# Finer input chunking, first-norm sums taken from the row transform, split PSUM hand-offs in the mode-mixing stage, and a reordered tail schedule

A Trainium2 kernel in raw Bass, reviewed for correctness before it was run.

## The reference

~~~python
import numpy as np
import jax
import jax.numpy as jnp
def _softmax(x, axis=-1):
    return jax.nn.softmax(x, axis=axis)
def _gelu(x):
    return jax.nn.gelu(x, approximate=True)
def _silu(x):
    return jax.nn.silu(x)
def _sigmoid(x):
    return jax.nn.sigmoid(x)
def _layernorm(x, axis=-1, eps=1e-05):
    m = jnp.mean(x, axis=axis, keepdims=True)
    v = jnp.var(x, axis=axis, keepdims=True)
    return (x - m) / jnp.sqrt(v + eps)
def _scatter_add(tgt, idx, src, axis=0):
    return tgt.at[idx].add(src)
def _segment_sum(src, seg, n):
    return jax.ops.segment_sum(src, seg, n)
kernel_name = 'mk_conv_preact_d2_conv_nchw128_r4_6f4025'
def setup_inputs(seed: int=0):
    np.random.seed(seed)
    _w = jnp.asarray
    def _rec_inputs():
        import jax
        import jax.numpy as jnp
        _gk = jax.random.key(seed)
        x = -7.109e-05 + 0.9999 * jax.random.normal(jax.random.fold_in(_gk, 1), (8, 32, 64, 64), jnp.float32)
        return x
    x = _rec_inputs()
    def _L0_conv_setup():
        import jax, jax.numpy as jnp
        import numpy as np
        B, CIN, COUT, NH, M1, M2, H, W = (8, 32, 32, 1, 32, 32, 64, 64)
        HC = COUT // NH
        key = jax.random.key(seed)
        k1, k2, k3 = jax.random.split(key, 3)
        x = jax.random.normal(k1, (B, CIN, H, W), jnp.float32)
        scales = jnp.asarray(0.01 * 2.0 ** np.arange(NH), jnp.float32)
        weight = jax.random.normal(k2, (NH, HC, HC, M1, M2), jnp.float32) * scales[:, None, None, None, None]
        fc_w = jax.random.normal(k3, (COUT, CIN), jnp.float32) * np.float32(np.sqrt(2.0 / (CIN + COUT)))
        fc_b = jnp.zeros((COUT,), jnp.float32)
        return {'x': x, 'weight': weight, 'fc_w': fc_w, 'fc_b': fc_b}
    _L0_conv_all = _L0_conv_setup()
    _L0_conv_in = {k: v for k, v in _L0_conv_all.items() if k in ('weight', 'fc_w', 'fc_b')}
    del _L0_conv_all
    def _L1_conv_setup():
        import jax, jax.numpy as jnp
        from jax import lax
        import numpy as np
        B, CIN, COUT, H, W = (16, 32, 32, 32, 32)
        K_NUM, KH, KW = (16, 3, 3)
        key = jax.random.key(seed)
        k1, k2, k3 = jax.random.split(key, 3)
        x = jax.random.normal(k1, (B, CIN, H, W), dtype=jnp.float32)
        dft_weight = jax.random.normal(k2, (K_NUM, COUT, CIN, KH, KW, 2), dtype=jnp.float32) * 0.1
        ksm_w = jax.random.normal(k3, (K_NUM, CIN), dtype=jnp.float32) * 0.05
        bias = jnp.zeros((COUT,), dtype=jnp.float32)
        fbm_scale = jnp.ones((1, COUT, 1, 1), dtype=jnp.float32)
        return {'x': x, 'dft_weight': dft_weight, 'ksm_w': ksm_w, 'bias': bias, 'fbm_scale': fbm_scale}
    _L1_conv_all = _L1_conv_setup()
    _L1_conv_in = {k: v for k, v in _L1_conv_all.items() if k in ('dft_weight', 'ksm_w', 'bias', 'fbm_scale')}
    del _L1_conv_all
    return {'x': x, 'L0_conv_weight': _L0_conv_in['weight'], 'L0_conv_fc_w': _L0_conv_in['fc_w'], 'L0_conv_fc_b': _L0_conv_in['fc_b'], 'L1_conv_dft_weight': _L1_conv_in['dft_weight'], 'L1_conv_ksm_w': _L1_conv_in['ksm_w'], 'L1_conv_bias': _L1_conv_in['bias'], 'L1_conv_fbm_scale': _L1_conv_in['fbm_scale']}
def reference(x, L0_conv_weight, L0_conv_fc_w, L0_conv_fc_b, L1_conv_dft_weight, L1_conv_ksm_w, L1_conv_bias, L1_conv_fbm_scale):
    import jax
    import jax.numpy as jnp
    def _L0_conv_ref(x, weight, fc_w, fc_b):
        import jax, jax.numpy as jnp
        import numpy as np
        B, CIN, COUT, NH, M1, M2, H, W = (8, 32, 32, 1, 32, 32, 64, 64)
        HC = COUT // NH
        x_ft = jnp.fft.rfftn(x, axes=(-2, -1))
        Wf = x_ft.shape[-1]
        m1, m2 = (min(M1, H), min(M2, Wf))
        w_c = weight[..., :m1, :m2].astype(x_ft.dtype)
        blk = jnp.einsum('bimn,hiomn->bhomn', x_ft[:, :, :m1, :m2], w_c)
        blk = blk.reshape(x.shape[0], NH * HC, m1, m2)
        out_ft = jnp.zeros((x.shape[0], COUT, H, Wf), x_ft.dtype).at[:, :, :m1, :m2].set(blk)
        xr = jnp.fft.irfftn(out_ft, s=(H, W), axes=(-2, -1))
        return jnp.einsum('bchw,oc->bohw', xr, fc_w) + fc_b[None, :, None, None]
    def _L1_conv_ref(x, dft_weight, ksm_w, bias, fbm_scale):
        import jax, jax.numpy as jnp
        from jax import lax
        import numpy as np
        B, CIN, COUT, H, W = (16, 32, 32, 32, 32)
        K_NUM, KH, KW = (16, 3, 3)
        b, cin, h, w = x.shape
        k_num, cout = (dft_weight.shape[0], dft_weight.shape[1])
        pooled = x.mean(axis=(2, 3))
        att = jax.nn.sigmoid(pooled @ ksm_w.T)
        att = jax.nn.softmax(att, axis=1)
        agg = jnp.einsum('bk,koihwc->boihwc', att, dft_weight)
        cw = agg[..., 0] + 1j * agg[..., 1]
        kernels = jnp.fft.ifft2(cw, axes=(-2, -1), norm='ortho').real
        kernels = jnp.clip(kernels, -10.0, 10.0)
        xr = x.reshape(1, b * cin, h, w)
        kr = kernels.reshape(b * cout, cin, KH, KW)
        out = lax.conv_general_dilated(xr, kr, window_strides=(1, 1), padding=[(1, 1), (1, 1)], dimension_numbers=('NCHW', 'OIHW', 'NCHW'), feature_group_count=b)
        out = out.reshape(b, cout, h, w) + bias[None, :, None, None]
        out = out * fbm_scale
        return out
    def _gn(v, G=32, eps=1e-05):
        B_, C_, H_, W_ = v.shape
        g = v.reshape(B_, G, C_ // G, H_, W_)
        m = jnp.mean(g, axis=(2, 3, 4), keepdims=True)
        s = jnp.var(g, axis=(2, 3, 4), keepdims=True)
        return ((g - m) / jnp.sqrt(s + eps)).reshape(v.shape)
    def _ln_c(v, eps=1e-06):
        m = jnp.mean(v, axis=1, keepdims=True)
        s = jnp.var(v, axis=1, keepdims=True)
        return (v - m) / jnp.sqrt(s + eps)
    def _ln_t(v, eps=1e-05):
        m = jnp.mean(v, axis=-1, keepdims=True)
        s = jnp.var(v, axis=-1, keepdims=True)
        return (v - m) / jnp.sqrt(s + eps)
    def _to_tokens(v):
        B_, C_, H_, W_ = v.shape
        return v.reshape(B_, C_, H_ * W_).transpose(0, 2, 1)
    def _from_tokens(t, like):
        B_, C_, H_, W_ = like.shape
        return t.transpose(0, 2, 1).reshape(B_, C_, H_, W_)
    x = x + _L0_conv_ref(_gn(x), L0_conv_weight, L0_conv_fc_w, L0_conv_fc_b)
    x = x + _L1_conv_ref(_gn(x), L1_conv_dft_weight, L1_conv_ksm_w, L1_conv_bias, L1_conv_fbm_scale)
    return x
_drawn_inputs = setup_inputs
def setup_inputs(seed=0):
    import zlib
    import numpy as np
    out = dict(_drawn_inputs(seed))
    spreads = {'L0_conv_fc_b': (0.0, 0.1), 'L1_conv_bias': (0.0, 0.1), 'L1_conv_fbm_scale': (1.0, 0.2)}
    factors = {}
    for name, (base, spread) in spreads.items():
        noise = np.random.default_rng([zlib.crc32(name.encode()), seed]).standard_normal(out[name].shape)
        drawn = base * np.exp(spread * noise) if base else spread * noise
        out[name] = jnp.asarray(drawn.astype(out[name].dtype))
    for name, factor in factors.items():
        out[name] = (out[name] * factor).astype(out[name].dtype)
    return out
~~~

## The kernel before

This version passed the check below.

Parts that the change does not touch are left out, as marked.

~~~python
from contextlib import ExitStack
import numpy as np
import concourse.bass as bass
from concourse import mybir
F32 = mybir.dt.float32
ALU = mybir.AluOpType
ACT = mybir.ActivationFunctionType
AX_X = mybir.AxisListType.X
B, C, H, W = 8, 32, 64, 64
M1 = 32
NPIX = H * W
EPS = 1e-5
K_NUM = 16
CLIP = 10.0
CHUNKS = [4, 8, 8, 8, 4]
FIRST = [sum(CHUNKS[:k]) for k in range(len(CHUNKS))]
SLOTS = 3
WP = W + 2
UB = 16
SIN60 = float(np.sqrt(3.0) / 2)
CONSTS = ["fwd_h", "fwd_cos", "fwd_sin", "fwd_nsin", "inv_re", "inv_im", "inv_w", "mean_c", "eye", "spread"]
MASK4 = 128 * len(CONSTS)
HALF2 = MASK4 + 4
MASKK = HALF2 + 2
NCONST = MASKK + 4
TAP_N = 9 * 32 + 1
P_FC, P_KSM, P_FCB, P_BIAS, P_SCALE = 0, 32, 48, 49, 50
NPARAM = 51
def constants():
# ... lines 30 to 64 left out
    put("mean_c", np.tile(np.eye(32), (4, 4)) / NPIX)
    put("eye", np.tile(np.eye(32), (4, 4)))
# ... lines 67 to 76 left out
def spectral_then_attention_conv(nc, x, w_modes, dft_w, params, scale, consts, out):
    with ExitStack() as ctx:
        def sb(name, n):
            return ctx.enter_context(nc.sbuf_tensor(name, [128, n], F32))
        def sem(name):
            return ctx.enter_context(nc.semaphore(name))
# ... lines 83 to 85 left out
        fold_buf = sb("fold_buf", 8192)
        y_buf = sb("y_buf", B * UB * WP)
        w_buf = sb("w_buf", B * (UB + 1) * WP)
        bd_buf = sb("bd_buf", 4096)
        q_buf = sb("q_buf", 4096)
        sq_trash, att_diag, spread_att = q_buf[:, 0:2048], q_buf[:, 2048:2560], q_buf[:, 2560:3072]
        r_buf = sb("r_buf", 4096)
        taps = sb("taps", 4 * TAP_N)
        conv_w = [sb(f"conv_w{r}", B * 3 * 32) for r in range(2)]
        fc_diag = sb("fc_diag", 128)
        sums1 = sb("sums1", 2 * 4 * 32)
        stat1 = sb("stat1", 8 * 7)
        bconst = sb("bconst", 2)
        kern = sb("kern", 3 * 288 + 32)
        st2 = sb("st2", 160)
        def const(name):
            k = 128 * CONSTS.index(name)
            return cst[:, k:k + 128]
        mask4 = cst[:, MASK4:MASK4 + 4]
        ones2 = cst[:, HALF2:HALF2 + 2]
        eye32 = const("eye")[:, 0:32]
        xh = x_buf[:].rearrange("p (q c w) -> p q c w", q=4, c=C)
# ... lines 108 to 118 left out
        ost = bd_buf[:, 0:2048].rearrange("p (s n) -> p s n", s=2)
        def x_squares(k):
            at = 2048 * (k % 2)
            return q_buf[:, at:at + 4 * W * CHUNKS[k]].rearrange("p (q c w) -> p q c w", q=4, w=W)
        mixed = q_buf[:].rearrange("p (nl b ml g) -> p nl b ml g", nl=8, b=B, ml=8)
        r_modes = r_buf[:].rearrange("p (g o y n) -> p g o y n", g=2, y=2, o=32)
        tap_n = taps[:].rearrange("p (k n) -> p k n", k=4)
        tap = tap_n[:, :, 0:288].rearrange("p k (t i) -> p k t i", t=9)
        cw = [t[:].rearrange("p (b k o) -> p b k o", b=B, k=3) for t in conv_w]
        s1v = sums1[:].rearrange("p (s q c) -> p s q c", s=2, q=4)
        mean1, msq1, var1, std1, rstd1, dc1, tmp1 = (stat1[:, 8 * k:8 * k + 8] for k in range(7))
        part = st2[:, 0:32].rearrange("p (g s b h) -> p g s b h", g=2, s=2, b=4)
        avg = st2[:, 32:48].rearrange("p (g s b) -> p g s b", g=2, s=2)
        names = ["rowsum", "var", "std", "rstd", "pool", "mdiag", "rdiag", "btot", "t", "centred", "const"]
        g2 = {k: st2[:, 48 + 8 * i:56 + 8 * i].rearrange("p (g b) -> p g b", g=2) for i, k in enumerate(names)}
        rd1, rsum = st2[:, 136:137], st2[:, 137:138]
        soft = sb("soft", 2 * 32)
        scale_row = sb("scale_row", 32)
        scale_in = sb("scale_in", 32)
        slot = [ctx.enter_context(nc.psum_tensor(f"slot{i}", [128, 1024], F32)) for i in range(SLOTS)]
        small = ctx.enter_context(nc.psum_tensor("small", [128, 512], F32))
        aggp = ctx.enter_context(nc.psum_tensor("aggp", [128, 512], F32))
# ... lines 141 to 145 left out
        xr_in = [sem(f"xr_in{k}") for k in range(4)]; dft_in = sem("dft_in"); stored = [sem(f"stored{k}") for k in range(2)]
        f1_done = sem("f1_done"); stat_done = sem("stat_done"); f2_done = sem("f2_done")
        mix_done = sem("mix_done"); fc_done = sem("fc_done"); i1_done = sem("i1_done")
        i2_done = sem("i2_done"); sum_done = sem("sum_done"); logits_done = sem("logits_done")
        spread_done = sem("spread_done"); agg_done = sem("agg_done")
        conv_done = sem("conv_done"); bias_done = sem("bias_done")
        sq_ready = sem("sq_ready"); y_ready = sem("y_ready"); std_ready = sem("std_ready")
        mixed_ready = sem("mixed_ready"); r_act = sem("r_act"); t_act = sem("t_act")
        sq2_ready = sem("sq2_ready"); std2_ready = sem("std2_ready"); exp_ready = sem("exp_ready")
        w1_ready = sem("w1_ready"); out_act = sem("out_act")
        fold_ready = sem("fold_ready"); sq_used = sem("sq_used"); sums_ready = sem("sums_ready")
        var_ready = sem("var_ready"); bd_ready = sem("bd_ready"); fcd_ready = sem("fcd_ready")
        r_dve = sem("r_dve"); t_dve = sem("t_dve"); xa_ready = sem("xa_ready"); out_dve = sem("out_dve")
        xb_in = [sem(f"xb_in{b}") for b in range(B)]
        kern_ready = sem("kern_ready")
        var2_ready = sem("var2_ready"); pool_ready = sem("pool_ready"); mdiag_ready = sem("mdiag_ready")
        sigmoid_ready = sem("sigmoid_ready"); num_ready = sem("num_ready"); ksum_ready = sem("ksum_ready")
        bias_ready = sem("bias_ready")
        mixed_dve = sem("mixed_dve")
        att_ready = sem("att_ready"); w0_ready = sem("w0_ready"); pads_ready = sem("pads_ready")
        dve = sem("dve_done")
# ... lines 167 to 174 left out
        for u in users:
            slot_of[u] = len(slot_of) % SLOTS
        slot_of.update({("mix", k): (slot_of["f2", 0], slot_of["f2", 1])[k % 2] for k in range(8)})
        slot_of["f2", 3] = slot_of["f2", 2]
        first = users.index(("fc", 0))
        slot_of.update({u: (slot_of["f2", 2] + n) % SLOTS for n, u in enumerate(users[first:])})
        freed = {"f1": lambda k: [(y_ready, k + 1)],
                 "f2": lambda k: [(bd_ready, 2 * (k + 1))],
                 "mix": lambda k: [(mixed_ready, 4 * (k + 1))] if k < 7 else [(mixed_ready, 30), (mixed_dve, 2)],
                 "fc": lambda k: [(r_act, 2 * (k + 1)), (r_dve, 2 * (k + 1))],
                 "i1": lambda k: [(t_act, k + 1), (t_dve, k + 1)],
                 "i2": lambda k: [(xa_ready, 2 * (k + 1))],
                 "conv": lambda k: [(out_act, k + 1), (out_dve, k + 1)]}
        def take_slot(pe, user):
            before = [u for u in users[:users.index(user)] if slot_of[u] == slot_of[user]]
            if before:
                stage, k = before[-1]
                for s, v in freed[stage](k):
                    pe.wait_ge(s, v)
            return slot[slot_of[user]]
        def mixed_part(k, t, xx):
            ml, nh = divmod(k, 2)
            ps = slot[slot_of["mix", k]][:].rearrange("p (nl x b g) -> p nl x b g", nl=8, x=2, b=B)
            src, dst = 32 * (2 * t + xx), 32 * (2 * t + nh)
            return mixed[dst:dst + 32, :, :, 4 * xx + ml, :], ps[src:src + 32, :, xx]
        def turned(k, half, g):
            dst = r_modes[:, g].rearrange("p o y (nq nl) -> p y nq o nl", nq=4)[:, :, :, :, 2 * k + half]
            c0 = 512 * half + 256 * g
            return dst, slot[slot_of["fc", k]][:, c0:c0 + 256].rearrange("p (y q o) -> p y q o", y=2, q=4)
        def rows(k, half):
            g, c0 = k // 4, 8 * (k % 4) + 4 * half
            dst = t_rows[:, g, :, :, c0:c0 + 4].rearrange("p x h c -> p c x h")
            return dst, slot[slot_of["i1", k]][:, 512 * half:512 * half + 512].rearrange("p (c x h) -> p c x h", c=4, x=2)
        def load_rows(eng, k, b, landed):
            p, q = divmod(b, 4)
            cs = slice(FIRST[k], FIRST[k] + CHUNKS[k])
            eng.dma_start(xh[64 * p:64 * p + 64, q, cs, :], x[b, cs].rearrange("c h w -> h c w")).then_inc(landed, 16)
        def rows_landed(eng, k):
            eng.wait_ge(xh_in[k], 16 * (B if k else B // 2))
            if k == 0:
                eng.wait_ge(xh_pool_in, 16 * (B // 2))
        block = ctx.enter_context(nc.Block())
        @block.sync
        def _(sp):
            sp.dma_start(cst[:, 0:128], consts[:, 0:128]).then_inc(fwd_h_in, 16)
            for k in range(len(CHUNKS)):
                for b in range(4 if k == 0 else 0, B):
                    load_rows(sp, k, b, xh_in[k])
            sp.dma_start(cst[:, 128:NCONST], consts[:, 128:NCONST]).then_inc(cst_in, 16)
            for xx in range(2):
                for mg in range(4):
                    m0 = 8 * mg + 4 * xx
                    sp.dma_start(modes[32 * mg:32 * mg + 32, 32 * xx:32 * xx + 32].rearrange("i o m n -> i o (m n)"),
                                 w_modes[0, :, :, m0:m0 + 4, :].rearrange("i o m n -> i o (m n)")).then_inc(modes_in, 16)
            for j in range(4):
                sp.dma_start(prm[32 * j:32 * j + 32, :], params).then_inc(prm_in, 16)
            sp.dma_start(scale_row[:], scale.partition_broadcast(128)).then_inc(scale_row_in, 16)
            sp.wait_ge(f1_done, 16)
            sp.wait_ge(sums_ready, len(CHUNKS))
            sp.dma_start(dft_sb.rearrange("p (k n) -> p k n", k=4),
                         dft_w.rearrange("(kg kl) o i kh kw z -> (kl o) kg (i kh kw z)", kg=4)).then_inc(dft_in, 16)
            sp.wait_ge(fold_ready, 2 * len(CHUNKS))
            sp.wait_ge(sq_ready, len(CHUNKS))
            for b in (0, 2, 1, 3, 4, 6, 5, 7):
                for j in range(4):
                    sp.dma_start(xr[32 * j:32 * j + 32, b],
                                 x[b].rearrange("c (u j) w -> j c u w", j=4)[j]).then_inc(xr_in[2 * (b // 4) + b % 2], 16)
            for n, b in enumerate((0, 2, 1, 3, 4, 6, 5, 7)):
                sp.wait_ge(xa_ready, 4 * (n // 2 + 1))
                sp.dma_start(xb[0:64, b, 1:UB + 1, 1:W + 1], xa[64:128, b, :, 1:W + 1]).then_inc(xb_in[b], 16)
                sp.dma_start(xb[64:128, b, 0:UB, 1:W + 1], xa[0:64, b, :, 1:W + 1]).then_inc(xb_in[b], 16)
            for b in range(B):
                sp.wait_ge(out_act, b + 1)
                parts = 2 if b == B - 1 else 1
                for n in range(parts):
                    if n == parts - 1:
                        sp.wait_ge(out_dve, b + 1)
                    us = slice(UB // parts * n, UB // parts * (n + 1))
                    for j in range(4):
                        sp.dma_start(out[b].rearrange("c (u j) w -> j c u w", j=4)[j, :, us],
                                     ost[32 * j:32 * j + 32, b % 2].rearrange("c (u w) -> c u w", w=W)[:, us]
                                     ).then_inc(stored[b % 2], 16)
            sp.wait_ge(stored[0], 16 * 4 * (B // 2))
            sp.wait_ge(stored[1], 16 * 4 * (B // 2 + 1))
        @block.gpsimd
        def _(gp):
# ... lines 261 to 272 left out
            steps = 0
            def step(ins):
                nonlocal steps
                steps += 1
                ins.then_inc(pool, 1)
                gp.wait_ge(pool, steps)
            def tt(o, p, q, op):
# ... lines 280 to 306 left out
            scaled(n3(1), n3(1), SIN60)
            tt(n3(3), n3(2), re[:, 0], ALU.add)
            tt(row(1), by_kernel(n3(3)), by_kernel(n3(1)), ALU.subtract)
            tt(row(2), by_kernel(n3(3)), by_kernel(n3(1)), ALU.add)
            nc.gpsimd.memset(tap_n[:, :, 288:289], 3.0).then_inc(taps_ready, 1)
        @block.scalar
        def _(act):
            def copy_y(k):
                act.wait_ge(f1_done, 2 * k + 2)
                act.activation(y_rows[:, :, :, 4 * k:4 * k + 4].rearrange("p e f c -> p c e f"),
                               slot[slot_of["f1", k]][:].rearrange("p (c e f) -> p c e f", c=4, e=2),
                               ACT.Copy).then_inc(y_ready, 1)
            copied = 0
            for k, n in enumerate(CHUNKS):
                rows_landed(act, k)
                if k >= 2:
                    act.wait_ge(sq_used, k - 1)
                act.activation(x_squares(k), xh[:, :, FIRST[k]:FIRST[k] + n, :], ACT.Square).then_inc(sq_ready, 1)
                while 4 * copied < (C if k == len(CHUNKS) - 1 else FIRST[k]):
                    copy_y(copied)
                    copied += 1
            act.wait_ge(var_ready, 1)
            act.activation(std1, var1, ACT.Sqrt).then_inc(std_ready, 1)
            for k in range(8):
                act.wait_ge(mix_done, k + 1)
                for t in range(2 if k < 7 else 1):
                    for xx in range(2):
                        act.activation(*mixed_part(k, t, xx), ACT.Copy).then_inc(mixed_ready, 1)
            for k in range(4):
                act.wait_ge(fc_done, 2 * k + 1)
                for g in range(2):
                    act.activation(*turned(k, 0, g), ACT.Copy).then_inc(r_act, 1)
            def copy_t(k):
                act.wait_ge(i1_done, 2 * k + 1)
                if k == 0:
                    act.wait_ge(taps_ready, 1)
                act.activation(*rows(k, 0), ACT.Copy).then_inc(t_act, 1)
            def squares(k, n):
                g, x, half = k // 4, (k // 2) % 2, k % 2
                act.wait_ge(xa_ready, 2 * k + 2)
                for y in range(2):
                    if n >= 1:
                        act.wait_ge(sq2_ready, 2 * n - 1 + y)
                    act.activation(sq_trash[:, 512 * y:512 * y + 512].rearrange("p (u w) -> p u w", u=8),
                                   xa[:, 4 * g + 2 * y + x, 8 * half:8 * half + 8, 1:W + 1], ACT.Square,
                                   accum_out=part[:, g, 1, 2 * y + x, half:half + 1]).then_inc(sq2_ready, 1)
            def finish_stats(g):
                act.wait_ge(var2_ready, g + 1)
                act.activation(g2["std"][:, g], g2["var"][:, g], ACT.Sqrt).then_inc(std2_ready, 1)
            def softmax(g):
                z = soft[0:K_NUM, 32 * g:32 * g + 32]
                act.wait_ge(logits_done, g + 1)
                act.activation(z[:, 0:4], small[0:K_NUM, 64:68], ACT.Exp, scale=-1.0 / NPIX).then_inc(exp_ready, 1)
                act.wait_ge(sigmoid_ready, g + 1)
                act.activation(z[:, 12:16], z[:, 8:12], ACT.Exp).then_inc(exp_ready, 1)
            def weights(g):
                act.wait_ge(kern_ready, g + 1)
                kt = kern[:, 576:864]
                for i in range(4):
                    for kh in range(3):
                        j = kh + 1
                        act.activation(conv_w[1][32 * j:32 * j + 32, 96 * (4 * g + i):96 * (4 * g + i) + 96],
                                       kt[32 * i:32 * i + 32, 96 * kh:96 * kh + 96], ACT.Copy).then_inc(w1_ready, 1)
            def out_copy(b):
                act.wait_ge(conv_done, 2 * b + 1)
                if b % 4 == 0:
                    act.wait_ge(bias_ready, b // 4 + 1)
                if b >= 2:
                    act.wait_ge(stored[b % 2], 64 * (b // 2))
                act.activation(ost[:, b % 2, 0:512], slot[slot_of["conv", b]][:, 0:512], ACT.Identity,
                               bias=g2["btot"][:, b // 4, b % 4:b % 4 + 1]).then_inc(out_act, 1)
# ... lines 378 to 381 left out
            copy_t(5)
            finish_stats(0)
            copy_t(6)
            softmax(0)
            copy_t(7)
            squares(4, 4)
            squares(5, 5)
            squares(6, 6)
            weights(0)
            squares(7, 7)
            finish_stats(1)
            out_copy(0)
            softmax(1)
            out_copy(1)
            weights(1)
            for b in range(2, B):
                out_copy(b)
        @block.vector
        def _(v):
            done = 0
            def chain(ins):
                nonlocal done
                done += 1
                ins.then_inc(dve, 1)
                v.wait_ge(dve, done)
            for k, n in enumerate(CHUNKS):
                cs = slice(FIRST[k], FIRST[k] + n)
                rows_landed(v, k)
                right, left = xh[:, :, cs, 32:64], xh[:, :, cs, 31::-1]
                for e, op in ((0, ALU.add), (1, ALU.subtract)):
                    nc.vector.tensor_tensor(fold[:, cs, e].rearrange("p c q w -> p q c w"), right, left,
                                            op).then_inc(fold_ready, 1)
                v.wait_ge(fold_ready, 2 * k + 1)
                nc.vector.tensor_reduce(s1v[:, 0, :, cs], fold[:, cs, 0].rearrange("p c q w -> p q c w"), AX_X,
                                        ALU.add).then_inc(sums_ready, 1)
                v.wait_ge(sq_ready, k + 1)
                nc.vector.tensor_reduce(s1v[:, 1, :, cs], x_squares(k), AX_X, ALU.add).then_inc(sq_used, 1)
            v.wait_ge(stat_done, 1)
            sp_ = small[:, 0:16].rearrange("p (s q p2) -> p s p2 q", s=2, q=4)
            nc.vector.tensor_scalar(mean1.rearrange("p (a b) -> p a b", a=2), sp_[:, 0], 1.0 / NPIX, None, ALU.mult)
            chain(nc.vector.tensor_scalar(msq1.rearrange("p (a b) -> p a b", a=2), sp_[:, 1], 1.0 / NPIX, EPS, ALU.mult, ALU.add))
            chain(nc.vector.tensor_tensor(tmp1, mean1, mean1, ALU.mult))
            nc.vector.tensor_tensor(var1, msq1, tmp1, ALU.subtract).then_inc(var_ready, 1)
            v.wait_ge(std_ready, 1)
            chain(nc.vector.reciprocal(rstd1, std1))
            chain(nc.vector.scalar_tensor_tensor(out=dc1, in0=mean1, scalar=float(NPIX), in1=rstd1, op0=ALU.mult, op1=ALU.mult))
            v.wait_ge(bd_zero, 2)
            for n in range(8):
                k, xx = divmod(n, 2)
                v.wait_ge(f2_done, n + 1)
                if k >= 2:
                    v.wait_ge(mix_done, 2 * (k - 1))
                z = slot[slot_of["f2", k]][:, 512 * xx:512 * xx + 512].rearrange("p (r b n) -> p r b n", r=2, b=B)
                for mg in range(4):
# ... lines 436 to 439 left out
                    if n == 0 and mg == 0:
                        chain(ins)
                        dc = bd[0][0:32, 0, 0, :, 0, 0]
                        chain(nc.vector.tensor_tensor(dc, dc, dc1[0:32], ALU.subtract))
                ins.then_inc(bd_ready, 1)
            v.wait_ge(prm_in, 64)
            v.wait_ge(cst_in, 16)
            nc.vector.tensor_tensor(fc_diag[:].rearrange("p (q o) -> p q o", q=4),
                                    prm[:, P_FC:P_FC + 32].unsqueeze(1).broadcast_to([128, 4, 32]),
                                    mask4.unsqueeze(2).broadcast_to([128, 4, 32]),
                                    ALU.mult).then_inc(fcd_ready, 1)
            chain(nc.vector.tensor_tensor(bconst[:, 0:1], prm[:, P_BIAS:P_BIAS + 1], prm[:, P_SCALE:P_SCALE + 1], ALU.mult))
            chain(nc.vector.tensor_tensor(bconst[:, 0:1], bconst[:, 0:1], prm[:, P_FCB:P_FCB + 1], ALU.add))
            v.wait_ge(mix_done, 8)
            for xx in range(2):
                nc.vector.tensor_copy(*mixed_part(7, 1, xx)).then_inc(mixed_dve, 1)
            for k in range(4):
                v.wait_ge(fc_done, 2 * k + 2)
                for g in range(2):
                    nc.vector.tensor_copy(*turned(k, 1, g)).then_inc(r_dve, 1)
            def copy_t(k):
                v.wait_ge(i1_done, 2 * k + 2)
# ... lines 462 to 464 left out
            def add_x(k):
# ... lines 466 to 468 left out
                for y in range(2):
                    b = 4 * g + 2 * y + x
                    us = slice(8 * half, 8 * half + 8)
                    nc.vector.scalar_tensor_tensor(
                        out=xa[:, b, us, 1:W + 1], in0=ps[:, :, y, :], scalar=mean1[:, b:b + 1],
                        in1=xr[:, b, us, :], op0=ALU.subtract, op1=ALU.add,
                        accum_out=part[:, g, 0, 2 * y + x, half:half + 1]).then_inc(xa_ready, 1)
            def bcast(ap, *shape):
                whole = list(ap.shape) + list(shape)
# ... lines 478 to 483 left out
            def variance(g):
# ... lines 485 to 489 left out
                nc.vector.scalar_tensor_tensor(out=g2["var"][:, g], in0=msq, scalar=EPS, in1=g2["t"][:, g],
                                               op0=ALU.add, op1=ALU.subtract).then_inc(var2_ready, 1)
            def pooled(g):
                chain(nc.vector.scalar_tensor_tensor(out=g2["centred"][:, g], in0=avg[:, g, 0], scalar=-float(NPIX // 4),
                                                     in1=g2["rowsum"][:, g], op0=ALU.mult, op1=ALU.add))
                v.wait_ge(std2_ready, g + 1)
                chain(nc.vector.reciprocal(g2["rstd"][:, g], g2["std"][:, g]))
                nc.vector.tensor_tensor(g2["pool"][:, g], g2["centred"][:, g], g2["rstd"][:, g], ALU.mult).then_inc(pool_ready, 1)
                nc.vector.tensor_tensor(g2["mdiag"][:, g], avg[:, g, 0], mask4, ALU.mult).then_inc(mdiag_ready, 1)
                chain(nc.vector.tensor_tensor(g2["rdiag"][:, g], g2["rstd"][:, g], mask4, ALU.mult))
                chain(nc.vector.tensor_reduce(rd1, g2["rdiag"][:, g], AX_X, ALU.add))
# ... lines 501 to 510 left out
            def by_group(g):
                z = soft[0:K_NUM, 32 * g:32 * g + 32]
                v.wait_ge(exp_ready, 2 * g + 2)
                nc.vector.tensor_tensor(z[:, 16:32].rearrange("p (k b) -> p k b", k=4),
                                        z[:, 12:16].unsqueeze(1).broadcast_to([K_NUM, 4, 4]),
                                        cst[0:K_NUM, MASKK:MASKK + 4].unsqueeze(2).broadcast_to([K_NUM, 4, 4]),
                                        ALU.mult).then_inc(num_ready, 1)
            def attention(g):
                v.wait_ge(spread_done, g + 1)
                nc.vector.tensor_tensor(
                    att_diag.rearrange("p (b k o) -> p b k o", b=4, k=4),
                    small[:, 128:144].rearrange("p (k b) -> p b k", k=4).unsqueeze(3).broadcast_to([128, 4, 4, 32]),
                    eye32.unsqueeze(1).unsqueeze(1).broadcast_to([128, 4, 4, 32]), ALU.mult).then_inc(att_ready, 1)
            def kernels(g):
                k0, k1, kt, ks = kern[:, 0:288], kern[:, 288:576], kern[:, 576:864], kern[:, 864:896]
# ... lines 526 to 532 left out
                chain(nc.vector.scalar_tensor_tensor(
                    out=taps_of, in0=k1.rearrange("p (t o) -> p t o", t=9), scalar=-CLIP,
                    in1=scale_in[:].unsqueeze(1).broadcast_to([128, 9, 32]), op0=ALU.max, op1=ALU.mult))
                nc.vector.tensor_tensor(kt[:, 128:160], kt[:, 128:160], eye32, ALU.add).then_inc(kern_ready, 1)
                v.wait_ge(kern_ready, g + 1)
                for i in range(4):
                    for kh in range(3):
                        at = 96 * (4 * g + i)
                        nc.vector.tensor_copy(conv_w[0][32 * kh:32 * kh + 32, at:at + 96],
                                              kt[32 * i:32 * i + 32, 96 * kh:96 * kh + 96]).then_inc(w0_ready, 1)
                nc.vector.tensor_reduce(ks, kt.rearrange("p (t o) -> p o t", t=9), AX_X, ALU.add).then_inc(ksum_ready, 1)
            def pads(g):
                bs = slice(4 * g, 4 * g + 4)
# ... lines 546 to 554 left out
            def out_copy(b):
# ... lines 556 to 560 left out
                nc.vector.tensor_scalar(ost[:, b % 2, 512:1024], slot[slot_of["conv", b]][:, 512:1024],
                                        g2["btot"][:, b // 4, b % 4:b % 4 + 1], None, ALU.add).then_inc(out_dve, 1)
            for k in range(5):
                copy_t(k)
# ... lines 565 to 598 left out
                out_copy(b)
        @block.tensor
        def _(pe):
            def f1(k):
                ps = take_slot(pe, ("f1", k))
                for half in range(2):
                    for i in range(4):
                        c, e = 4 * k + 2 * half + i // 2, i % 2
                        last = pe.matmul(ps[:, 512 * half + 128 * i:512 * half + 128 * i + 128],
                                         fold[:, c, e].rearrange("p q w -> p (q w)"), const("fwd_h"), start=True, stop=True)
                    last.then_inc(f1_done, 1)
            def f2(k):
                whole = take_slot(pe, ("f2", k))
                for xx in range(2):
                    f2_half(whole[:, 512 * xx:512 * xx + 512], 4 * xx + k)
            def f2_half(ps, ml):
                def y(e, p, r):
                    f = 64 * p + 32 * r + 4 * ml
                    return y_rows[:, e, f:f + 4, :].rearrange("w g c -> w (g c)")
                for p in range(2):
                    re, im = ps[:, 128 * p:128 * p + 128], ps[:, 256 + 128 * p:384 + 128 * p]
                    pe.matmul(re, y(0, p, 0), const("fwd_cos"), start=True, stop=False)
                    pe.matmul(re, y(1, p, 1), const("fwd_sin"), start=False, stop=True)
                    pe.matmul(im, y(0, p, 1), const("fwd_cos"), start=True, stop=False)
                    last = pe.matmul(im, y(1, p, 0), const("fwd_nsin"), start=False, stop=True)
                last.then_inc(f2_done, 1)
            def mix(k):
                ps = take_slot(pe, ("mix", k))
                ml, nh = divmod(k, 2)
                if nh == 0:
                    pe.wait_ge(bd_ready, 2 * (ml + 1))
                if k == 0:
                    pe.wait_ge(modes_in, 16 * 8)
                for nl in range(8):
                    for t in range(2):
                        n = 16 * t + 8 * nh + nl
                        last = pe.matmul(ps[64 * t:64 * t + 64, 128 * nl:128 * nl + 128], modes[:, :, ml, n],
                                         bd[ml % 2][:, n].rearrange("p x b g r -> p (x b g r)"), start=True, stop=True)
                last.then_inc(mix_done, 1)
            def fc(k):
                ps = take_slot(pe, ("fc", k))
                for half in range(2):
                    for bb in range(4):
                        last = pe.matmul(ps[:, 512 * half + 128 * bb:512 * half + 128 * bb + 128],
                                         mixed[:, 2 * k + half, 2 * bb:2 * bb + 2].rearrange("p b m g -> p (b m g)"),
                                         fc_diag[:], start=True, stop=True)
                    last.then_inc(fc_done, 1)
            def i1(k):
                ps = take_slot(pe, ("i1", k))
                g, c0 = k // 4, 8 * (k % 4)
                for half in range(2):
                    for i in range(4):
                        for r, e in ((0, "inv_re"), (1, "inv_im")):
                            col = 512 * half + 128 * i
                            last = pe.matmul(ps[64 * r:64 * r + 64, col:col + 128], r_modes[:, g, c0 + 4 * half + i].rearrange("p y n -> p (y n)"),
                                             const(e), start=True, stop=True)
                    last.then_inc(i1_done, 1)
            def i2(k):
                ps = take_slot(pe, ("i2", k))
                g, x, u0 = k // 4, (k // 2) % 2, 8 * (k % 2)
                for u in range(8):
                    h = 4 * (u0 + u)
                    last = pe.matmul(ps[:, 128 * u:128 * u + 128],
                                     t_rows[:, g, x, h:h + 4, :].rearrange("p j c -> p (j c)"), const("inv_w"),
                                     start=True, stop=True)
                last.then_inc(i2_done, 1)
            def sum_rows(g):
                pe.wait_ge(xa_ready, 8 * (g + 1))
# ... lines 667 to 669 left out
                pe.matmul(small[:, 32:48], const("mean_c"), part[:, g].rearrange("p s b h -> p (s b h)"),
                          start=True, stop=True).then_inc(sum_done, 1)
            def logits(g):
                pe.wait_ge(pool_ready, g + 1)
                pe.matmul(small[0:K_NUM, 64:68], prm[:, P_KSM:P_KSM + K_NUM], g2["pool"][:, g], start=True,
                          stop=True).then_inc(logits_done, 1)
            def spread(g):
                pe.wait_ge(num_ready, g + 1)
                pe.matmul(small[:, 128:144], const("spread")[0:K_NUM], soft[0:K_NUM, 32 * g + 16:32 * g + 32],
                          start=True, stop=True).then_inc(spread_done, 1)
            def aggregate(g):
                pe.wait_ge(att_ready, g + 1)
                if g == 0:
                    pe.wait_ge(taps_ready, 1)
                for kg in range(4):
                    for i in range(4):
                        last = pe.matmul(aggp[32 * i:32 * i + 32, 0:TAP_N],
                                         att_diag[:, 128 * i + 32 * kg:128 * i + 32 * kg + 32],
                                         tap_n[:, kg], start=(kg == 0), stop=(kg == 3))
                last.then_inc(agg_done, 1)
            def mean_through_kernels(g):
                pe.wait_ge(ksum_ready, g + 1)
                pe.wait_ge(mdiag_ready, g + 1)
                for j in range(4):
                    last = pe.matmul(small[32 * j:32 * j + 32, 160:164], kern[:, 864:896], g2["mdiag"][:, g],
                                     start=True, stop=True)
                last.then_inc(bias_done, 1)
            def conv(b, half):
                if half == 0:
                    g = b // 4
# ... lines 700 to 706 left out
                ps = slot[slot_of["conv", b]]
                u0 = 8 * half
                for kw in range(3):
                    for j, (r, src, u) in enumerate(((1, xb, u0), (0, xa, u0), (1, xa, u0), (0, xb, u0 + 1))):
                        last = pe.matmul(ps[32 * j:32 * j + 32, 512 * half:512 * half + 512], cw[r][:, b, kw, :],
                                         src[:, b, u:u + 8, kw:kw + W], start=(kw == 0), stop=(kw == 2))
                last.then_inc(conv_done, 1)
            pe.wait_ge(fwd_h_in, 16)
            for k in range(8):
                chunk = max(i for i in range(len(CHUNKS)) if FIRST[i] <= 4 * k)
                if FIRST[chunk] == 4 * k:
                    pe.wait_ge(fold_ready, 2 * chunk + 2)
                f1(k)
            pe.wait_ge(cst_in, 16)
            pe.wait_ge(sums_ready, len(CHUNKS))
            pe.wait_ge(sq_used, len(CHUNKS))
            for s in range(2):
                for q in range(4):
                    for mg in range(4):
                        col = 8 * s + 2 * q
                        last = pe.matmul(small[32 * mg:32 * mg + 32, col:col + 2], s1v[:, s, q, :], ones2,
                                         start=True, stop=True)
            last.then_inc(stat_done, 1)
            pe.wait_ge(y_ready, 8)
            f2(0)
            f2(1)
            f2(2)
            for k in range(4):
                mix(k)
            f2(3)
            for k in range(4, 8):
                mix(k)
            pe.wait_ge(mixed_ready, 30)
            pe.wait_ge(mixed_dve, 2)
            pe.wait_ge(fcd_ready, 1)
            for k in range(4):
                fc(k)
            pe.wait_ge(r_act, 8)
            pe.wait_ge(r_dve, 8)
            for k in range(5):
                i1(k)
            pe.wait_ge(t_act, 4)
            pe.wait_ge(t_dve, 4)
            for k in range(4):
                i2(k)
            i1(5)
            sum_rows(0)
            i1(6)
            logits(0)
            i1(7)
            spread(0)
            pe.wait_ge(t_act, 8)
            pe.wait_ge(t_dve, 8)
            i2(4)
            aggregate(0)
            i2(5)
            i2(6)
            mean_through_kernels(0)
            i2(7)
            conv(0, 0)
            sum_rows(1)
            conv(0, 1)
            logits(1)
            conv(1, 0)
            conv(1, 1)
            spread(1)
            conv(2, 0)
            aggregate(1)
# ... lines 775 to 781 left out
_OUT = (B, C, H, W)
def kernel(**inputs):
# ... lines 784 to 792 left out
    args = [nc.dram_tensor(n, a.shape, F32, kind="ExternalInput").ap() for n, a in arrays.items()]
    out = nc.dram_tensor("out", _OUT, F32, kind="ExternalOutput").ap()
# ... lines 795 to 798 left out
~~~

## The change

The change shortens the critical path of the fused spectral and attention convolution. The last input channels arrive in smaller chunks. The first norm's mean is read from the zero-frequency column of the row transform instead of a separate vector reduction over `fold`. The last mixing slot and the last `f2` slot are handed over one PSUM bank at a time so that consumers start earlier. The tensor and scalar programs are reordered so that small dependent matmuls no longer stall the large ones.

~~~diff
--- before.py
+++ after.py
@@ -11,9 +11,9 @@
 NPIX = H * W
 EPS = 1e-5
 K_NUM = 16
 CLIP = 10.0
-CHUNKS = [4, 8, 8, 8, 4]
+CHUNKS = [8, 8, 8, 4, 2, 2]
 FIRST = [sum(CHUNKS[:k]) for k in range(len(CHUNKS))]
 SLOTS = 3
 WP = W + 2
 UB = 16
@@ -92,9 +92,9 @@
         r_buf = sb("r_buf", 4096)
         taps = sb("taps", 4 * TAP_N)
         conv_w = [sb(f"conv_w{r}", B * 3 * 32) for r in range(2)]
         fc_diag = sb("fc_diag", 128)
-        sums1 = sb("sums1", 2 * 4 * 32)
+        row_sq = sb("row_sq", 4 * 32)[:].rearrange("p (q c) -> p q c", q=4)
         stat1 = sb("stat1", 8 * 7)
         bconst = sb("bconst", 2)
         kern = sb("kern", 3 * 288 + 32)
         st2 = sb("st2", 160)
@@ -124,9 +124,8 @@
         r_modes = r_buf[:].rearrange("p (g o y n) -> p g o y n", g=2, y=2, o=32)
         tap_n = taps[:].rearrange("p (k n) -> p k n", k=4)
         tap = tap_n[:, :, 0:288].rearrange("p k (t i) -> p k t i", t=9)
         cw = [t[:].rearrange("p (b k o) -> p b k o", b=B, k=3) for t in conv_w]
-        s1v = sums1[:].rearrange("p (s q c) -> p s q c", s=2, q=4)
         mean1, msq1, var1, std1, rstd1, dc1, tmp1 = (stat1[:, 8 * k:8 * k + 8] for k in range(7))
         part = st2[:, 0:32].rearrange("p (g s b h) -> p g s b h", g=2, s=2, b=4)
         avg = st2[:, 32:48].rearrange("p (g s b) -> p g s b", g=2, s=2)
         names = ["rowsum", "var", "std", "rstd", "pool", "mdiag", "rdiag", "btot", "t", "centred", "const"]
@@ -152,9 +151,9 @@
         sq_ready = sem("sq_ready"); y_ready = sem("y_ready"); std_ready = sem("std_ready")
         mixed_ready = sem("mixed_ready"); r_act = sem("r_act"); t_act = sem("t_act")
         sq2_ready = sem("sq2_ready"); std2_ready = sem("std2_ready"); exp_ready = sem("exp_ready")
         w1_ready = sem("w1_ready"); out_act = sem("out_act")
-        fold_ready = sem("fold_ready"); sq_used = sem("sq_used"); sums_ready = sem("sums_ready")
+        fold_ready = sem("fold_ready"); sq_used = sem("sq_used");
         var_ready = sem("var_ready"); bd_ready = sem("bd_ready"); fcd_ready = sem("fcd_ready")
         r_dve = sem("r_dve"); t_dve = sem("t_dve"); xa_ready = sem("xa_ready"); out_dve = sem("out_dve")
         xb_in = [sem(f"xb_in{b}") for b in range(B)]
         kern_ready = sem("kern_ready")
@@ -179,9 +178,9 @@
         first = users.index(("fc", 0))
         slot_of.update({u: (slot_of["f2", 2] + n) % SLOTS for n, u in enumerate(users[first:])})
         freed = {"f1": lambda k: [(y_ready, k + 1)],
                  "f2": lambda k: [(bd_ready, 2 * (k + 1))],
-                 "mix": lambda k: [(mixed_ready, 4 * (k + 1))] if k < 7 else [(mixed_ready, 30), (mixed_dve, 2)],
+                 "mix": lambda k: [(mixed_ready, 4 * (k + 1))] if k < 7 else [(mixed_ready, 32), (mixed_dve, 4)],
                  "fc": lambda k: [(r_act, 2 * (k + 1)), (r_dve, 2 * (k + 1))],
                  "i1": lambda k: [(t_act, k + 1), (t_dve, k + 1)],
                  "i2": lambda k: [(xa_ready, 2 * (k + 1))],
                  "conv": lambda k: [(out_act, k + 1), (out_dve, k + 1)]}
@@ -191,13 +190,14 @@
                 stage, k = before[-1]
                 for s, v in freed[stage](k):
                     pe.wait_ge(s, v)
             return slot[slot_of[user]]
-        def mixed_part(k, t, xx):
+        def mixed_part(k, t, xx, bank=None):
             ml, nh = divmod(k, 2)
             ps = slot[slot_of["mix", k]][:].rearrange("p (nl x b g) -> p nl x b g", nl=8, x=2, b=B)
             src, dst = 32 * (2 * t + xx), 32 * (2 * t + nh)
-            return mixed[dst:dst + 32, :, :, 4 * xx + ml, :], ps[src:src + 32, :, xx]
+            nls = slice(0, 8) if bank is None else slice(4 * bank, 4 * bank + 4)
+            return mixed[dst:dst + 32, nls, :, 4 * xx + ml, :], ps[src:src + 32, nls, xx]
         def turned(k, half, g):
             dst = r_modes[:, g].rearrange("p o y (nq nl) -> p y nq o nl", nq=4)[:, :, :, :, 2 * k + half]
             c0 = 512 * half + 256 * g
             return dst, slot[slot_of["fc", k]][:, c0:c0 + 256].rearrange("p (y q o) -> p y q o", y=2, q=4)
@@ -208,19 +208,27 @@
         def load_rows(eng, k, b, landed):
             p, q = divmod(b, 4)
             cs = slice(FIRST[k], FIRST[k] + CHUNKS[k])
             eng.dma_start(xh[64 * p:64 * p + 64, q, cs, :], x[b, cs].rearrange("c h w -> h c w")).then_inc(landed, 16)
+        def load_channel(eng, c, p, landed):
+            eng.dma_start(xh[64 * p:64 * p + 64, :, c, :], x[4 * p:4 * p + 4, c].rearrange("q h w -> h q w")
+                          ).then_inc(landed, 16)
         def rows_landed(eng, k):
-            eng.wait_ge(xh_in[k], 16 * (B if k else B // 2))
+            eng.wait_ge(xh_in[k], 16 * (B // 2 if k == 0 else B if CHUNKS[k] > 2 else 2 * CHUNKS[k]))
             if k == 0:
                 eng.wait_ge(xh_pool_in, 16 * (B // 2))
         block = ctx.enter_context(nc.Block())
         @block.sync
         def _(sp):
             sp.dma_start(cst[:, 0:128], consts[:, 0:128]).then_inc(fwd_h_in, 16)
-            for k in range(len(CHUNKS)):
-                for b in range(4 if k == 0 else 0, B):
-                    load_rows(sp, k, b, xh_in[k])
+            for k, n in enumerate(CHUNKS):
+                if n > 2:
+                    for b in range(4 if k == 0 else 0, B):
+                        load_rows(sp, k, b, xh_in[k])
+                else:
+                    for c in range(FIRST[k], FIRST[k] + n):
+                        for p in range(2):
+                            load_channel(sp, c, p, xh_in[k])
             sp.dma_start(cst[:, 128:NCONST], consts[:, 128:NCONST]).then_inc(cst_in, 16)
             for xx in range(2):
                 for mg in range(4):
                     m0 = 8 * mg + 4 * xx
@@ -228,10 +236,9 @@
                                  w_modes[0, :, :, m0:m0 + 4, :].rearrange("i o m n -> i o (m n)")).then_inc(modes_in, 16)
             for j in range(4):
                 sp.dma_start(prm[32 * j:32 * j + 32, :], params).then_inc(prm_in, 16)
             sp.dma_start(scale_row[:], scale.partition_broadcast(128)).then_inc(scale_row_in, 16)
-            sp.wait_ge(f1_done, 16)
-            sp.wait_ge(sums_ready, len(CHUNKS))
+            sp.wait_ge(f1_done, 8)
             sp.dma_start(dft_sb.rearrange("p (k n) -> p k n", k=4),
                          dft_w.rearrange("(kg kl) o i kh kw z -> (kl o) kg (i kh kw z)", kg=4)).then_inc(dft_in, 16)
             sp.wait_ge(fold_ready, 2 * len(CHUNKS))
             sp.wait_ge(sq_ready, len(CHUNKS))
@@ -311,9 +318,9 @@
             nc.gpsimd.memset(tap_n[:, :, 288:289], 3.0).then_inc(taps_ready, 1)
         @block.scalar
         def _(act):
             def copy_y(k):
-                act.wait_ge(f1_done, 2 * k + 2)
+                act.wait_ge(f1_done, k + 1)
                 act.activation(y_rows[:, :, :, 4 * k:4 * k + 4].rearrange("p e f c -> p c e f"),
                                slot[slot_of["f1", k]][:].rearrange("p (c e f) -> p c e f", c=4, e=2),
                                ACT.Copy).then_inc(y_ready, 1)
             copied = 0
@@ -327,12 +334,13 @@
                     copied += 1
             act.wait_ge(var_ready, 1)
             act.activation(std1, var1, ACT.Sqrt).then_inc(std_ready, 1)
             for k in range(8):
-                act.wait_ge(mix_done, k + 1)
-                for t in range(2 if k < 7 else 1):
-                    for xx in range(2):
-                        act.activation(*mixed_part(k, t, xx), ACT.Copy).then_inc(mixed_ready, 1)
+                for bank in (None,) if k < 7 else (0, 1):
+                    act.wait_ge(mix_done, k + 1 + (bank or 0))
+                    for t in range(2 if k < 7 else 1):
+                        for xx in range(2):
+                            act.activation(*mixed_part(k, t, xx, bank), ACT.Copy).then_inc(mixed_ready, 1)
             for k in range(4):
                 act.wait_ge(fc_done, 2 * k + 1)
                 for g in range(2):
                     act.activation(*turned(k, 0, g), ACT.Copy).then_inc(r_act, 1)
@@ -384,11 +392,11 @@
             copy_t(6)
             softmax(0)
             copy_t(7)
             squares(4, 4)
+            weights(0)
             squares(5, 5)
             squares(6, 6)
-            weights(0)
             squares(7, 7)
             finish_stats(1)
             out_copy(0)
             softmax(1)
@@ -403,24 +411,37 @@
                 nonlocal done
                 done += 1
                 ins.then_inc(dve, 1)
                 v.wait_ge(dve, done)
-            for k, n in enumerate(CHUNKS):
-                cs = slice(FIRST[k], FIRST[k] + n)
+            def fold_x(k):
+                cs = slice(FIRST[k], FIRST[k] + CHUNKS[k])
                 rows_landed(v, k)
                 right, left = xh[:, :, cs, 32:64], xh[:, :, cs, 31::-1]
                 for e, op in ((0, ALU.add), (1, ALU.subtract)):
                     nc.vector.tensor_tensor(fold[:, cs, e].rearrange("p c q w -> p q c w"), right, left,
                                             op).then_inc(fold_ready, 1)
-                v.wait_ge(fold_ready, 2 * k + 1)
-                nc.vector.tensor_reduce(s1v[:, 0, :, cs], fold[:, cs, 0].rearrange("p c q w -> p q c w"), AX_X,
-                                        ALU.add).then_inc(sums_ready, 1)
+            def sum_squares(k, c0, c1):
                 v.wait_ge(sq_ready, k + 1)
-                nc.vector.tensor_reduce(s1v[:, 1, :, cs], x_squares(k), AX_X, ALU.add).then_inc(sq_used, 1)
+                ins = nc.vector.tensor_reduce(row_sq[:, :, FIRST[k] + c0:FIRST[k] + c1], x_squares(k)[:, :, c0:c1],
+                                              AX_X, ALU.add)
+                if c1 == CHUNKS[k]:
+                    ins.then_inc(sq_used, 1)
+            fold_x(0)
+            sum_squares(0, 0, 8)
+            fold_x(1)
+            sum_squares(1, 0, 8)
+            fold_x(2)
+            sum_squares(2, 0, 4)
+            fold_x(3)
+            sum_squares(2, 4, 8)
+            fold_x(4)
+            fold_x(5)
+            for k in range(3, len(CHUNKS)):
+                sum_squares(k, 0, CHUNKS[k])
             v.wait_ge(stat_done, 1)
-            sp_ = small[:, 0:16].rearrange("p (s q p2) -> p s p2 q", s=2, q=4)
-            nc.vector.tensor_scalar(mean1.rearrange("p (a b) -> p a b", a=2), sp_[:, 0], 1.0 / NPIX, None, ALU.mult)
-            chain(nc.vector.tensor_scalar(msq1.rearrange("p (a b) -> p a b", a=2), sp_[:, 1], 1.0 / NPIX, EPS, ALU.mult, ALU.add))
+            nc.vector.tensor_scalar(mean1, small[:, 0:8], 1.0 / NPIX, None, ALU.mult)
+            chain(nc.vector.tensor_scalar(msq1.rearrange("p (a b) -> p a b", a=2),
+                                          small[:, 8:16].rearrange("p (q a) -> p a q", a=2), 1.0 / NPIX, EPS, ALU.mult, ALU.add))
             chain(nc.vector.tensor_tensor(tmp1, mean1, mean1, ALU.mult))
             nc.vector.tensor_tensor(var1, msq1, tmp1, ALU.subtract).then_inc(var_ready, 1)
             v.wait_ge(std_ready, 1)
             chain(nc.vector.reciprocal(rstd1, std1))
@@ -449,11 +470,12 @@
                                     mask4.unsqueeze(2).broadcast_to([128, 4, 32]),
                                     ALU.mult).then_inc(fcd_ready, 1)
             chain(nc.vector.tensor_tensor(bconst[:, 0:1], prm[:, P_BIAS:P_BIAS + 1], prm[:, P_SCALE:P_SCALE + 1], ALU.mult))
             chain(nc.vector.tensor_tensor(bconst[:, 0:1], bconst[:, 0:1], prm[:, P_FCB:P_FCB + 1], ALU.add))
-            v.wait_ge(mix_done, 8)
-            for xx in range(2):
-                nc.vector.tensor_copy(*mixed_part(7, 1, xx)).then_inc(mixed_dve, 1)
+            for bank in range(2):
+                v.wait_ge(mix_done, 8 + bank)
+                for xx in range(2):
+                    nc.vector.tensor_copy(*mixed_part(7, 1, xx, bank)).then_inc(mixed_dve, 1)
             for k in range(4):
                 v.wait_ge(fc_done, 2 * k + 2)
                 for g in range(2):
                     nc.vector.tensor_copy(*turned(k, 1, g)).then_inc(r_dve, 1)
@@ -601,16 +623,24 @@
         def _(pe):
             def f1(k):
                 ps = take_slot(pe, ("f1", k))
                 for half in range(2):
-                    for i in range(4):
-                        c, e = 4 * k + 2 * half + i // 2, i % 2
-                        last = pe.matmul(ps[:, 512 * half + 128 * i:512 * half + 128 * i + 128],
-                                         fold[:, c, e].rearrange("p q w -> p (q w)"), const("fwd_h"), start=True, stop=True)
-                    last.then_inc(f1_done, 1)
+                    c0 = 4 * k + 2 * half
+                    chunk = max(i for i in range(len(CHUNKS)) if FIRST[i] <= c0)
+                    for e in range(2):
+                        pe.wait_ge(fold_ready, 2 * chunk + 1 + e)
+                        for c in range(c0, c0 + 2):
+                            col = 128 * (2 * (c - 4 * k) + e)
+                            last = pe.matmul(ps[:, col:col + 128], fold[:, c, e].rearrange("p q w -> p (q w)"),
+                                             const("fwd_h"), start=True, stop=True)
+                last.then_inc(f1_done, 1)
             def f2(k):
-                whole = take_slot(pe, ("f2", k))
+                whole = slot[slot_of["f2", k]]
+                if k < 3:
+                    take_slot(pe, ("f2", k))
                 for xx in range(2):
+                    if k == 3:
+                        pe.wait_ge(bd_ready, 5 + xx)
                     f2_half(whole[:, 512 * xx:512 * xx + 512], 4 * xx + k)
             def f2_half(ps, ml):
                 def y(e, p, r):
                     f = 64 * p + 32 * r + 4 * ml
@@ -633,8 +663,10 @@
                     for t in range(2):
                         n = 16 * t + 8 * nh + nl
                         last = pe.matmul(ps[64 * t:64 * t + 64, 128 * nl:128 * nl + 128], modes[:, :, ml, n],
                                          bd[ml % 2][:, n].rearrange("p x b g r -> p (x b g r)"), start=True, stop=True)
+                    if k == 7 and nl == 3:
+                        last.then_inc(mix_done, 1)
                 last.then_inc(mix_done, 1)
             def fc(k):
                 ps = take_slot(pe, ("fc", k))
                 for half in range(2):
@@ -712,58 +744,58 @@
                                          src[:, b, u:u + 8, kw:kw + W], start=(kw == 0), stop=(kw == 2))
                 last.then_inc(conv_done, 1)
             pe.wait_ge(fwd_h_in, 16)
             for k in range(8):
-                chunk = max(i for i in range(len(CHUNKS)) if FIRST[i] <= 4 * k)
-                if FIRST[chunk] == 4 * k:
-                    pe.wait_ge(fold_ready, 2 * chunk + 2)
                 f1(k)
             pe.wait_ge(cst_in, 16)
-            pe.wait_ge(sums_ready, len(CHUNKS))
             pe.wait_ge(sq_used, len(CHUNKS))
-            for s in range(2):
-                for q in range(4):
-                    for mg in range(4):
-                        col = 8 * s + 2 * q
-                        last = pe.matmul(small[32 * mg:32 * mg + 32, col:col + 2], s1v[:, s, q, :], ones2,
-                                         start=True, stop=True)
+            for q in range(4):
+                for mg in range(4):
+                    pe.matmul(small[32 * mg:32 * mg + 32, 8 + 2 * q:10 + 2 * q], row_sq[:, q, :], ones2,
+                              start=True, stop=True)
+            pe.wait_ge(y_ready, 8)
+            for p in range(2):
+                for mg in range(4):
+                    last = pe.matmul(small[32 * mg:32 * mg + 32, 4 * p:4 * p + 4], y_rows[:, 0, 64 * p, :], mask4,
+                                     start=True, stop=True)
             last.then_inc(stat_done, 1)
-            pe.wait_ge(y_ready, 8)
             f2(0)
             f2(1)
             f2(2)
             for k in range(4):
                 mix(k)
             f2(3)
             for k in range(4, 8):
                 mix(k)
-            pe.wait_ge(mixed_ready, 30)
-            pe.wait_ge(mixed_dve, 2)
             pe.wait_ge(fcd_ready, 1)
             for k in range(4):
+                if k % 2 == 0:
+                    pe.wait_ge(mixed_ready, 30 + k)
+                    pe.wait_ge(mixed_dve, 2 + k)
                 fc(k)
-            pe.wait_ge(r_act, 8)
-            pe.wait_ge(r_dve, 8)
-            for k in range(5):
+            pe.wait_ge(r_act, 7)
+            pe.wait_ge(r_dve, 7)
+            for k in range(4):
                 i1(k)
+            i1(4)
             pe.wait_ge(t_act, 4)
             pe.wait_ge(t_dve, 4)
             for k in range(4):
                 i2(k)
             i1(5)
+            i1(6)
             sum_rows(0)
-            i1(6)
+            i1(7)
             logits(0)
-            i1(7)
-            spread(0)
             pe.wait_ge(t_act, 8)
             pe.wait_ge(t_dve, 8)
             i2(4)
+            spread(0)
+            i2(5)
             aggregate(0)
-            i2(5)
             i2(6)
+            i2(7)
             mean_through_kernels(0)
-            i2(7)
             conv(0, 0)
             sum_rows(1)
             conv(0, 1)
             logits(1)
~~~

## The check

The check is the build for the chip, then a run in the instruction-level simulator with its race detector on. The run must end, and the outputs must be finite and agree with the reference within bounds. The ways it can end:

A. it passes
B. a data race: two accesses to the same memory (SBUF, PSUM or DRAM) that nothing orders, a PSUM bank conflict among them
C. a semaphore race: a wait that different increments can meet, or an increment or clear that is not ordered with a wait and can change what the wait sees
D. deadlock or hang: instructions wait on each other for ever, whether the build finds the cycle, the simulator stops, or the run times out
E. NaN or inf turns up in an output or on the way
F. wrong values: finite, but they differ from the reference by more than the check allows
G. a read of memory that was never written or still holds another tile's data, or an access out of bounds
H. the build refuses the kernel: no space, an operand or instruction that the hardware rules do not allow, or a check of the builder such as low-precision accumulation
I. the chip stops the program with an error

## The review, before the run

**Chunks and loads.** `FIRST` becomes [0, 8, 16, 24, 28, 30], covering 32 channels. Each two-channel chunk issues 2 × 2 `load_channel` DMAs, which gives 64. `rows_landed` waits 16·2·2 = 64. Chunk 3 waits 128 for eight DMAs, and chunk 0 waits 64 on each of its two queues. Every wait is for the full total, which the DMA page of the Trainium skill requires. `b = 4p + q` agrees between the two loaders.

**Squares buffer.** `x_squares` alternates two halves of `q_buf`. `sq_used` rises once per chunk, with chunk 2 counted only at `c1 == 8`, so the total is 6. The scalar wait `sq_used >= k-1` still names chunk k−2. Walking both engines to chunk 5: `sum_squares(3)` needs `sq_ready` 4, which needs only `sq_used` 2. No cycle forms.

**`fold`.** `f1` waits `2 * chunk + 1 + e` for each parity. For k=7 that is 9, 10, 11, 12, and twelve increments exist. PE may read parity 0 while the vector engine writes parity 1, but the elements are disjoint. The column formula reproduces the old placement. `f1_done` now counts 8, and both `copy_y` and the sync wait were changed. The vector reduction over `fold` is gone, so `f1_done >= 8` suffices before `dft_sb` is loaded, if it overlays `fold`.

**Statistics.** `y_rows[:, 0, 64 * p, :]` is the even fold, real row, frequency zero. Contracting it with `mask4` gives channel sums for b = 4p+q in columns 0–7. The existing correction `dc1` (NPIX·mean·rstd) implies that the forward transform is unscaled. The squares land at 8+2q+p and are read with `"p (q a) -> p a q"`, again in b order. All 128 partitions of columns 0–15 are written before `stat_done`.

**`f2(3)`.** It drops `take_slot` and waits `bd_ready` 5, then 6. Increment 5 is n=4, the last read of bank 0 of `f2(2)`; increment 6 covers bank 1. Each half is one 2 KiB bank, so writer and reader sit in different banks. The PSUM page of the Trainium skill counts collisions per bank and quadrant.

**Mix 7.** `mix_done` reaches 8 after nl=3 and 9 at the end. Scalar and vector wait 8 and 9 for banks 0 and 1. Scalar reads quadrants 0–1 and vector reads 2–3. `mixed_ready` totals 28+4 = 32 and `mixed_dve` totals 4. `fc(0)` and `fc(1)` read nl 0–3 after 30 and 2; `fc(2)` and `fc(3)` wait 32 and 4. nl is outermost in `mixed`, so early reads miss the late writes. The freed counts were updated.

**`r_act`/`r_dve` at 7.** The seventh increment is k=3, g=0, so all of g=0 is ready for `i1(0)` to `i1(3)`. `i1(4)` reads g=1 and has no explicit wait for 8. Slots rotate by three from `fc(0)`, so `i1(2)` reuses the slot of `fc(3)`. `take_slot` waits there for `r_act` 8 and `r_dve` 8, which precedes `i1(4)`.

**Tail order, the least trusted place.** `spread(0)` now follows the `t_act`/`t_dve` 8 waits and `i2(4)`. This hangs only if the vector program runs `attention(0)` before `copy_t(7)`. `mean_through_kernels(0)` now follows `i2(7)`, which needs `xa_ready` 10. This hangs only if the vector engine waits on `bias_done` before `add_x(4)`.

That vector order is not shown. The old PE order allowed both cases, but each is an unnatural schedule. On the scalar side, `softmax(0)` before `copy_t(7)` needs `logits` but not `spread`. Moving `weights(0)` before `squares(5, 5)` is safe: `kern_ready` depends on `aggregate(0)`, which needs no later scalar work. For `logits(0)`, `spread(0)` and `mean_through_kernels(0)` the shared `small` bank stays ordered through `pool_ready`, `num_ready` and `ksum_ready`.

**Names.** `s1v` and `sums_ready` are gone from every visible use. A leftover use in hidden lines would stop the build.

Chances: A 0.86, B 0.04, C 0.01, D 0.04, E 0.01, F 0.02, G 0.01, H 0.01, I 0.00.

Forecast: A.

## The result

The version passed the check.

## Why

The run settles that the version ends, is free of reported races and agrees with the reference. Which line carries each place is read from the code; no variant with a part removed was run.

**Squares buffer.** Chunks 2 and 4 share a half of `q_buf`, and the scalar engine's `act.wait_ge(sq_used, k - 1)` asks for 3 before chunk 4. Chunk 2 is now reduced in two pieces, and `if c1 == CHUNKS[k]:` holds its increment until the second. If both pieces incremented, chunk 4's squares could overwrite values that the second piece had still to read (not run).

**Changed totals.** `f1_done` rises once per `f1`, so it ends at 8. The sync wait became `sp.wait_ge(f1_done, 8)` and the scalar wait `act.wait_ge(f1_done, k + 1)`. A leftover wait for 16 would never be met (not run). `fold_ready` ends at 12; `f1(7)` waits for 9 and 10 in chunk 4, then 11 and 12 in chunk 5.

**Means.** `y_rows[:, 0, 64 * p, :]` against `mask4` puts b = 4p + q in columns 0 to 7. Squares land at 8 + 2q + p, and `"p (q a) -> p a q"` restores the b order. `stat_done` sits on the last matmul of the second group, and PE completes matmuls in order. Reading both groups in one layout would mix up batch statistics (not run).

**Bank hand-over.** `f2(3)` reuses the slot of `f2(2)`. `pe.wait_ge(bd_ready, 5 + xx)` waits for n=4, the last reader of bank 0, then n=5 for bank 1. Mix 7 raises `mix_done` to 8 after `nl == 3` and to 9 at its end. Both readers take one bank per step. `fc(0)` and `fc(1)` read nl 0 to 3 after 30 and 2. `fc(2)` and `fc(3)` read nl 4 to 7 after 32 and 4. The `freed` entry for mix 7 was raised to match; at 30 and 2 the table would have released that slot with bank 1 still unread, leaving its next user to the explicit waits before `fc` (not run).

**Waits for 7.** The seventh `r_act` and `r_dve` increments are k=3, g=0, so all of g=0 is written for `i1(0)` to `i1(3)`. `i1(4)` reads g=1. The wait for 8 comes from `take_slot` in `i1(2)`, which follows `fc(3)` in its slot if `fc` and `i1` follow each other in `users`. It precedes `i1(4)` on the same engine. With more slots this indirect guard could disappear (not run).

**Tail.** `spread(0)` now stands behind the waits for `t_act` and `t_dve` at 8. `mean_through_kernels(0)` stands behind `i2(7)`, and scalar `weights(0)` stands before `squares(5, 5)`. Among slot users the PE order is unchanged, so on PE only matmuls outside the slots move. That the run ends shows that the vector program's order admits all three moves. The printed lines do not prove it alone. They also do not show the users list in full, the `fold` overlay or the scale of the transform.

## On a chip

The `f2(3)` and mix 7 hand-overs let PE write one PSUM bank of a slot while another engine reads its neighbour; the Trainium skill's PSUM page reports different banks as clean on trn2, but this kernel was not run there. The check also says nothing about whether the smaller loads and earlier hand-overs save time.

## The review in hindsight

The forecast of A was right. What decided it was counting the changed semaphores to their new totals and matching the changed waits: `f1_done` to 8, `mix_done` to 9, `mixed_ready` to 32, `mixed_dve` to 4. The strongest single step was finding the wait for 8 that `i1(4)` seems to lack inside `take_slot` of `i1(2)`.

One step was closed too early. "Moving `weights(0)` before `squares(5, 5)` is safe: `kern_ready` depends on `aggregate(0)`, which needs no later scalar work" checks only the PE side. `kern_ready` is raised by the vector program in `kernels(0)`. Had that program waited for a result of `squares(5, 5)` or `squares(6, 6)` before `kernels(0)`, the move would have closed a cycle. The review held the other two tail moves open for exactly this reason, and this one belonged with them. The run shows that no such wait bites.

## What to carry to other kernels

When a hand-off is split into smaller pieces, recount the semaphore's total and match every wait against it, including waits kept in a table such as `freed`. When a piece is released early, check that the layout puts late writes where early readers do not look, and for PSUM that writer and reader are in different banks. When a wait is lowered, look for the instruction that now supplies the missing order, and note that it may be a slot rule elsewhere. When instructions move on one engine, walk every engine on the path between producer and waiter.
